# A change to a kernel

A Trainium2 kernel in Tile for eight cores. Each change is traced through the code before it is run; then its result is given, and at the end why.

## The reference

~~~python
import numpy as np
import jax
import jax.numpy as jnp
def _softmax(x, axis=-1):
    return jax.nn.softmax(x, axis=axis)
def _gelu(x):
    return jax.nn.gelu(x, approximate=True)
def _silu(x):
    return jax.nn.silu(x)
def _sigmoid(x):
    return jax.nn.sigmoid(x)
def _layernorm(x, axis=-1, eps=1e-05):
    m = jnp.mean(x, axis=axis, keepdims=True)
    v = jnp.var(x, axis=axis, keepdims=True)
    return (x - m) / jnp.sqrt(v + eps)
def _scatter_add(tgt, idx, src, axis=0):
    return tgt.at[idx].add(src)
def _segment_sum(src, seg, n):
    return jax.ops.segment_sum(src, seg, n)
kernel_name = 'mk_adj_preln_d1_adj_r2_d2340b'
def setup_float32(seed: int=0):
    np.random.seed(seed)
    _w = jnp.asarray
    def _rec_inputs():
        import jax
        import jax.numpy as jnp
        _gk = jax.random.key(0)
        x = -0.0005207 + 1.001 * jax.random.normal(jax.random.fold_in(_gk, 1), (8192, 128), jnp.float32)
        _a = jax.random.bernoulli(jax.random.fold_in(_gk, 2), 0.000244141, (8192, 8192))
        _a = jnp.logical_or(_a, jnp.swapaxes(_a, -1, -2))
        _a = jnp.logical_or(_a, jnp.eye(8192, dtype=bool))
        _af = _a.astype(jnp.float32)
        _af = _af * jax.random.uniform(jax.random.fold_in(_gk, 3), (8192, 8192), jnp.float32, 0.05, 1)
        adj = _af
        return (x, adj)
    x, adj = _rec_inputs()
    def _L0_gnn_setup():
        import jax, jax.numpy as jnp
        import numpy as np
        N = 4096
        D_IN = 128
        D_OUT = 128
        key = jax.random.key(0)
        k1, k2, k3 = jax.random.split(key, 3)
        x = jax.random.normal(k1, (N, D_IN), dtype=jnp.float32)
        adj = jax.random.uniform(k2, (N, N), dtype=jnp.float32)
        W = jax.random.normal(k3, (D_OUT, D_IN), dtype=jnp.float32) * (1.0 / np.sqrt(D_IN))
        return {'x': x, 'adj': adj, 'W': W}
    _L0_gnn_all = _L0_gnn_setup()
    _L0_gnn_in = {k: v for k, v in _L0_gnn_all.items() if k in ('W',)}
    del _L0_gnn_all
    return {'x': x, 'adj': adj, 'L0_gnn_W': _L0_gnn_in['W']}
def reference_float32(x, adj, L0_gnn_W):
    import jax
    import jax.numpy as jnp
    def _L0_gnn_ref(x, adj, W):
        import jax, jax.numpy as jnp
        import numpy as np
        N = 4096
        D_IN = 128
        D_OUT = 128
        A_hat = adj + jnp.eye(adj.shape[0], dtype=adj.dtype)
        d_inv_sqrt = jnp.sum(A_hat, axis=1) ** (-0.5)
        A_norm = d_inv_sqrt[:, None] * A_hat * d_inv_sqrt[None, :]
        support = x @ W.T
        out = A_norm @ support
        return jax.nn.relu(out)
    h = jnp.maximum(_layernorm(x, axis=-1), 0.0)
    x = x + _L0_gnn_ref(h, adj, L0_gnn_W)
    return x
_drawn_inputs = setup_float32
def setup_float32(seed=0):
    import zlib
    import numpy as np
    out = dict(_drawn_inputs(seed))
    spreads = {}
    factors = {}
    for name, (base, spread) in spreads.items():
        noise = np.random.default_rng([zlib.crc32(name.encode()), seed]).standard_normal(out[name].shape)
        drawn = base * np.exp(spread * noise) if base else spread * noise
        out[name] = jnp.asarray(drawn.astype(out[name].dtype))
    for name, factor in factors.items():
        out[name] = (out[name] * factor).astype(out[name].dtype)
    return out
def setup_inputs():
    return {k: jnp.asarray(v).astype(jnp.bfloat16) for k, v in setup_float32(0).items()}
def reference(**inputs):
    out = reference_float32(**{k: v.astype(jnp.float32) for k, v in inputs.items()})
    return jax.tree.map(lambda v: v.astype(jnp.bfloat16), out)
~~~

## The kernel

This version passes the check below.

~~~python
import concourse.bass as bass
from concourse import mybir
from concourse.masks import make_identity
F32 = mybir.dt.float32
BF = mybir.dt.bfloat16
U32 = mybir.dt.uint32
ACTF = mybir.ActivationFunctionType
ALU = mybir.AluOpType
ENG = mybir.EngineType
N = 8192
D = 128
R = 8
ROWS = N // R
NT = ROWS // 32
CA = 1600
EPS = 1e-5
UNITS = [2] * 15 + [1, 1]
LAG = 2
def input_shard_spec():
    s = ("core_a", "core_b", "hbm")
    return {"x": (s, None), "adj": (s, None)}
def kernel(tc, ins, outs):
    nc = tc.nc
    x, adj, w = ins["x"], ins["adj"], ins["L0_gnn_W"]
    out = outs[0]
    ne = len(UNITS)
    starts = [sum(UNITS[:e]) for e in range(ne)]
    unit_of = [e for e in range(ne) for _ in range(UNITS[e])]
    with (
        tc.sbuf_pool(name="big", bufs=1) as big,
        tc.psum_pool(name="ps", bufs=1) as ps,
        tc.psum_pool(name="ps2", bufs=2) as ps2,
    ):
        at = big.tile([128, NT, ROWS], U32, name="at")
        h_all = big.tile([128, NT, 2, D], BF, name="h_all")
        xin = big.tile([128, 8, 2048], BF, name="xin")
        gath = xin[:, 0:4, :].rearrange("p t x -> p (t x)").rearrange("p (r f z) -> p r f z", r=R, f=2)
        d_in = [big.tile([128, UNITS[e], 2], F32, name=f"d_in{e}") for e in range(ne)]
        d_out = [big.tile([16, UNITS[e], 2], F32, name=f"d_out{e}") for e in range(ne)]
        d_sq = [big.tile([16, UNITS[e], 2], F32, name=f"d_sq{e}") for e in range(ne)]
        ident = big.tile([128, 128], F32, name="ident")
        identb = big.tile([128, 128], BF, name="identb")
        sel = big.tile([128, 32], F32, name="sel")
        zero = big.tile([128, 512], BF, name="zero")
        xs = big.tile([128, 16, D], BF, name="xs")
        hs = big.tile([128, 16, D], BF, name="hs")
        st = big.tile([128, 16, 6], F32, name="st")
        mv = big.tile([128, 16, 2], F32, name="mv")
        rs = big.tile([128, 16], F32, name="rs")
        nb = big.tile([128, 16], F32, name="nb")
        wsb = big.tile([128, D], BF, name="wsb")
        wt = big.tile([128, D], BF, name="wt")
        pa = big.tile([128, NT], F32, name="pa")
        pd = big.tile([128, NT], F32, name="pd")
        junk_a = big.tile([128, CA], BF, name="junk_a")
        junk_d = big.tile([128, (2048 - CA) // 2], BF, name="junk_d")
        d32 = big.tile([32, 32], F32, name="d32")
        d_nat = big.tile([128, 2, 4], F32, name="d_nat")
        dh_nat = big.tile([128, 8, D], BF, name="dh_nat")
        oT = big.tile([128, ROWS], BF, name="oT")
        yv = big.tile([128, 2, 512], F32, name="yv")
        o_sb = big.tile([128, 2, 512], BF, name="o_sb")
        acc = [ps.tile([128, 512], F32, name=f"acc{k}") for k in range(2)]
        with (
            tc.collective(
                replica_groups=[list(range(R))],
                shared_outs=[h_all[:], gath] + [t[:] for t in d_in],
                sems=ne + 3,
            ) as cc,
            tc.manual_schedule(),
        ):
            make_identity(nc, ident[:])
            xp = x.rearrange("(g c a e) d -> g a c (e d)", g=8, c=4, a=16)
            for g in range(8):
                nc.gpsimd.dma_start(
                    xs[16 * g : 16 * g + 16, 0:8, :].rearrange("a (c e) d -> a c (e d)", e=2), xp[g]
                )
            for f in range(2):
                nc.scalar.dma_start(
                    xs[:, 8 + 4 * f : 12 + 4 * f, :],
                    x[512 * f : 512 * f + 512].rearrange("(p u) d -> p u d", u=4),
                )
            nc.scalar.dma_start(wsb[:], w[:, :])
            nc.vector.memset(zero[:], 0.0)
            x_units = {}
            def load(u):
                xt = xin[:, 2 * (u % 4) : 2 * (u % 4) + 2, :]
                for q in range(4):
                    nc.sync.dma_start(
                        xt[32 * q : 32 * q + 32],
                        adj[64 * u : 64 * u + 64, 2048 * q : 2048 * q + 2048].rearrange(
                            "(t b) x -> b t x", b=32
                        ),
                    )
                x_units[u] = xt
            def group(t):
                xt = x_units[t // 2]
                v = xt[:, t % 2, :]
                nc.vector.transpose(
                    out=at[:, :, 32 * t : 32 * t + 32],
                    in_=v.bitcast(U32).rearrange("p (s c a) -> p c s a", s=2, a=16),
                )
                n = (2048 - CA) // 2
                nc.scalar.activation(
                    out=junk_a[:], in_=v[:, 0:CA], func=ACTF.Copy, accum_out=pa[:, t : t + 1]
                )
                nc.vector.scalar_tensor_tensor(
                    out=junk_d[:],
                    in0=v[:, CA : CA + n],
                    scalar=1.0,
                    in1=v[:, CA + n : 2048],
                    op0=ALU.mult,
                    op1=ALU.add,
                    accum_out=pd[:, t : t + 1],
                )
            def layernorm(lo):
                for k in range(lo, lo + 8):
                    nc.vector.bn_stats(out=st[:, k, :], in_=xs[:, k, :])
                for k in range(lo, lo + 8):
                    nc.vector.bn_aggr(out=mv[:, k, :], in_=st[:, k, :])
                s = slice(lo, lo + 8)
                nc.vector.tensor_scalar(
                    out=rs[:, s], in0=mv[:, s, 1], scalar1=EPS, scalar2=None, op0=ALU.add
                )
                nc.scalar.activation(out=rs[:, s], in_=rs[:, s], func=ACTF.Sqrt)
                nc.vector.reciprocal(out=rs[:, s], in_=rs[:, s])
                nc.vector.scalar_tensor_tensor(
                    out=nb[:, s], in0=mv[:, s, 0], scalar=-1.0, in1=rs[:, s], op0=ALU.mult, op1=ALU.mult
                )
                for k in range(lo, lo + 8):
                    nc.gpsimd.tensor_scalar(
                        out=hs[:, k, :],
                        in0=xs[:, k, :],
                        scalar1=rs[:, k : k + 1],
                        scalar2=nb[:, k : k + 1],
                        op0=ALU.mult,
                        op1=ALU.add,
                    )
                nc.vector.tensor_scalar(
                    out=hs[:, s, :], in0=hs[:, s, :], scalar1=0.0, scalar2=None, op0=ALU.max
                )
            rowsum_ps = {}
            def combine(e):
                p = ps2.tile([16, UNITS[e], 2], F32, name="comb")
                s = slice(starts[e], starts[e] + UNITS[e])
                for par in range(2):
                    for k, part in enumerate((pa, pd)):
                        nc.tensor.matmul(
                            p[:, :, par], lhsT=sel[:, par::2], rhs=part[:, s], start=k == 0, stop=k == 1
                        )
                rowsum_ps[e] = p
            def invsqrt(e):
                nc.scalar.activation(out=d_sq[e][:], in_=rowsum_ps[e][:], func=ACTF.Sqrt, bias=1.0)
                nc.vector.reciprocal(out=d_out[e][:], in_=d_sq[e][:])
            def send_d(e):
                inc = cc.remote_dma_broadcast_einops(
                    d_in[e][:].rearrange("p t e -> p (t e)"),
                    d_out[e][:].rearrange("p t e -> p (t e)"),
                    remote_sem=cc.sems[e],
                    repeat="R a f -> S (R a) f",
                )
                cc.wait_inc(cc.sems[e], inc, acquire=[d_in[e][:]])
            def scale(e):
                s, n = starts[e], UNITS[e]
                if e >= ne - 2:
                    for k in range(n):
                        for par in range(2):
                            hv = h_all[:, s + k, par, :]
                            nc.vector.tensor_scalar(
                                out=hv, in0=hv, scalar1=d_in[e][:, k, par : par + 1], scalar2=None, op0=ALU.mult
                            )
                else:
                    hv = h_all[:, s : s + n].rearrange("p t e d -> p (t e) d")
                    dv = d_in[e][:].rearrange("p t e -> p (t e)").unsqueeze(2)
                    nc.gpsimd.tensor_tensor(
                        out=hv, in0=hv, in1=dv.to_broadcast([128, 2 * n, D]), op=ALU.mult
                    )
            atb = at[:].rearrange("p c i -> p (c i)").bitcast(BF).rearrange("p (c i e) -> p c e i", c=NT, e=2)
            def mm(c, par, i0, i1, stop=False):
                while i0 < i1:
                    bank = i0 // 512
                    hi = min(i1, 512 * bank + 512)
                    nc.tensor.matmul(
                        acc[bank][:, i0 - 512 * bank : hi - 512 * bank],
                        lhsT=h_all[:, c, par, :],
                        rhs=atb[:, c, par, i0:hi],
                        start=False,
                        stop=stop,
                        skip_group_check=True,
                    )
                    i0 = hi
            done = [[False] * ne for _ in range(ne)]
            def main(je, ie, i_bank=None, stop=False):
                blocks = [b for b in range(ie + 1) if not done[je][b]]
                if not blocks:
                    return
                runs = []
                for b in blocks:
                    lo, hi = 32 * starts[b], 32 * (starts[b] + UNITS[b])
                    if runs and runs[-1][1] == lo:
                        runs[-1][1] = hi
                    else:
                        runs.append([lo, hi])
                    done[je][b] = True
                for k in range(UNITS[je]):
                    for par in range(2):
                        for lo, hi in runs:
                            mm(starts[je] + k, par, lo, hi)
            for u in range(4):
                load(u)
            nc.gpsimd.tensor_copy(identb[:], ident[:])
            nc.gpsimd.tensor_add(sel[:], ident[:, 0:32], ident[:, 32:64])
            nc.gpsimd.tensor_add(sel[:], sel[:], ident[:, 64:96])
            nc.gpsimd.tensor_add(sel[:], sel[:], ident[:, 96:128])
            wps = ps2.tile([128, D], BF, name="wps")
            nc.tensor.transpose(wps[:], wsb[:], identb[:])
            for k in range(2):
                nc.tensor.matmul(acc[k][:], lhsT=zero[:, 0:128], rhs=zero[:], start=True, stop=False, skip_group_check=True)
            pending = None
            for t in range(NT):
                e = unit_of[t]
                group(t)
                if t % 2 == 1 and t // 2 + 4 < NT // 2:
                    load(t // 2 + 4)
                if t == 0:
                    nc.vector.tensor_copy(wt[:], wps[:])
                if t == 1:
                    layernorm(0)
                    inc = cc.remote_dma_broadcast_einops(
                        h_all[:].rearrange("p c e d -> p (c e d)"),
                        hs[:, 0:8, :].rearrange("p k d -> p (k d)"),
                        remote_sem=cc.sems[ne],
                        repeat="R (g a) f -> S (R a) (g f)",
                        sizes={"g": 8, "a": 16},
                    )
                    cc.wait_inc(cc.sems[ne], inc, acquire=[h_all[:]])
                if t == 8:
                    layernorm(8)
                if pending is not None:
                    invsqrt(pending)
                    send_d(pending)
                    if pending - 1 >= 0:
                        scale(pending - 1)
                    pending = None
                if t == starts[e] + UNITS[e] - 1:
                    combine(e)
                    last = e == ne - 1
                    if last:
                        invsqrt(e)
                        send_d(e)
                    else:
                        pending = e
                    if e >= LAG:
                        main(e - LAG, e)
                        if e % 2 == 1 or last:
                            for je in range(e - LAG):
                                main(je, e)
            dps = ps2.tile([32, 32], F32, name="comb")
            nc.tensor.matmul(dps[:], lhsT=pa[:], rhs=sel[:], start=True, stop=False)
            nc.tensor.matmul(dps[:], lhsT=pd[:], rhs=sel[:], start=False, stop=True)
            nc.scalar.activation(out=d32[:], in_=dps[:], func=ACTF.Sqrt, bias=1.0)
            nc.vector.reciprocal(out=d32[:], in_=d32[:])
            for f in range(2):
                nc.scalar.dma_start(
                    d_nat[:, f, :], d32[16 * f : 16 * f + 16, :]
                )
            scale(ne - 2)
            main(ne - 2, ne - 1)
            nc.gpsimd.tensor_tensor(
                out=dh_nat[:],
                in0=hs[:, 8:16, :],
                in1=d_nat[:].rearrange("p f u -> p (f u)").unsqueeze(2).to_broadcast([128, 8, D]),
                op=ALU.mult,
            )
            for f in range(2):
                for u in range(4):
                    nc.tensor.matmul(
                        acc[f][:, u::4],
                        lhsT=dh_nat[:, 4 * f + u, :],
                        rhs=identb[:],
                        start=False,
                        stop=False,
                        skip_group_check=True,
                    )
            scale(ne - 1)
            for f in range(2):
                k0 = starts[ne - 1]
                for k in range(UNITS[ne - 1]):
                    for par in range(2):
                        mm(k0 + k, par, 512 * f, 512 * f + 512, stop=(k == UNITS[ne - 1] - 1 and par == 1))
                if f == 0:
                    nc.scalar.copy(out=oT[:, 0:512], in_=acc[0][:])
                else:
                    nc.vector.tensor_copy(oT[:, 512:1024], acc[1][:])
            for f in range(2):
                y = ps.tile([128, 4, D], F32, name=f"y{f}")
                for u in range(4):
                    nc.tensor.matmul(
                        y[:, u, :], lhsT=oT[:, 512 * f + u : 512 * f + 512 : 4], rhs=wt[:], start=u == 0, stop=u == 3,
                        skip_group_check=True,
                    )
                yf = yv[:, f, :].rearrange("p (u d) -> p u d", u=4)
                nc.vector.tensor_tensor(
                    out=yf, in0=y[:], in1=d_nat[:, f, :].unsqueeze(2).to_broadcast([128, 4, D]), op=ALU.mult
                )
                nc.vector.scalar_tensor_tensor(
                    out=o_sb[:, f, :],
                    in0=yv[:, f, :],
                    scalar=0.0,
                    in1=xs[:, 8 + 4 * f : 12 + 4 * f, :].rearrange("p u d -> p (u d)"),
                    op0=ALU.max,
                    op1=ALU.add,
                )
                inc = cc.remote_dma_broadcast_einops(
                    gath[:, :, f, :],
                    o_sb[:, f, :],
                    remote_sem=cc.sems[ne + 1 + f],
                    repeat="R p f -> S p R f",
                )
                cc.wait_inc(cc.sems[ne + 1 + f], inc, acquire=[gath[:, :, f, :]])
            for f in range(2):
                nc.sync.dma_start(
                    out.rearrange("(r f p u) d -> f p r (u d)", r=R, f=2, u=4)[f], gath[:, :, f, :]
                )
~~~

## The check

Each version is built for the chip and then run in the instruction-level simulator with its race detector on. The run must end, and the outputs must be finite and agree with the reference within bounds. A version can fail by a data race, a semaphore race, a deadlock, NaN or inf, wrong values, a read of memory that it has not written, or a refusal by the build. The simulator fills memory that was never written with NaN and refuses most reads of bytes that still belong to an earlier tile. Tile gives a tile its slot at its first write; tiles of one tag take their slots in the order in which the code first writes them, while other ready work may be reordered; a deadlock over slots is found when the kernel is built.

## Change 1, to the kernel above

~~~diff
--- before.py
+++ after.py
@@ -12,9 +12,9 @@
 R = 8
 ROWS = N // R
 NT = ROWS // 32
-CA = 1600
+CA = 1664
 EPS = 1e-5
-UNITS = [2] * 15 + [1, 1]
+UNITS = [4, 4] + [2] * 11 + [1, 1]
 LAG = 2
 def input_shard_spec():
     s = ("core_a", "core_b", "hbm")
@@ -33,8 +33,8 @@
     ):
         at = big.tile([128, NT, ROWS], U32, name="at")
         h_all = big.tile([128, NT, 2, D], BF, name="h_all")
-        xin = big.tile([128, 8, 2048], BF, name="xin")
-        gath = xin[:, 0:4, :].rearrange("p t x -> p (t x)").rearrange("p (r f z) -> p r f z", r=R, f=2)
+        xin = [big.tile([128, 4, 2048], BF, name=f"xin{k}") for k in range(2)]
+        gath = xin[1][:].rearrange("p t x -> p (t x)").rearrange("p (r f z) -> p r f z", r=R, f=2)
         d_in = [big.tile([128, UNITS[e], 2], F32, name=f"d_in{e}") for e in range(ne)]
         d_out = [big.tile([16, UNITS[e], 2], F32, name=f"d_out{e}") for e in range(ne)]
         d_sq = [big.tile([16, UNITS[e], 2], F32, name=f"d_sq{e}") for e in range(ne)]
@@ -42,24 +42,27 @@
         identb = big.tile([128, 128], BF, name="identb")
         sel = big.tile([128, 32], F32, name="sel")
         zero = big.tile([128, 512], BF, name="zero")
-        xs = big.tile([128, 16, D], BF, name="xs")
-        hs = big.tile([128, 16, D], BF, name="hs")
-        st = big.tile([128, 16, 6], F32, name="st")
-        mv = big.tile([128, 16, 2], F32, name="mv")
-        rs = big.tile([128, 16], F32, name="rs")
-        nb = big.tile([128, 16], F32, name="nb")
+        xp = big.tile([128, 8, D], BF, name="xp")
+        xn = big.tile([128, 2, 4 * D], BF, name="xn")
+        hs = big.tile([128, 8, D], BF, name="hs")
+        st = big.tile([128, 8, 6], F32, name="st")
+        mv = big.tile([128, 8, 2], F32, name="mv")
+        rs = big.tile([128, 8], F32, name="rs")
+        nb = big.tile([128, 8], F32, name="nb")
+        hT = big.tile([128, ROWS], BF, name="hT")
+        hw = big.tile([128, 8, D], BF, name="hw")
         wsb = big.tile([128, D], BF, name="wsb")
         wt = big.tile([128, D], BF, name="wt")
         pa = big.tile([128, NT], F32, name="pa")
         pd = big.tile([128, NT], F32, name="pd")
         junk_a = big.tile([128, CA], BF, name="junk_a")
-        junk_d = big.tile([128, (2048 - CA) // 2], BF, name="junk_d")
-        d32 = big.tile([32, 32], F32, name="d32")
+        junk_d = big.tile([128, 1024], BF, name="junk_d")
+        d32 = big.tile([16, 2, 32], F32, name="d32")
         d_nat = big.tile([128, 2, 4], F32, name="d_nat")
-        dh_nat = big.tile([128, 8, D], BF, name="dh_nat")
         oT = big.tile([128, ROWS], BF, name="oT")
         yv = big.tile([128, 2, 512], F32, name="yv")
         o_sb = big.tile([128, 2, 512], BF, name="o_sb")
+        y = [ps.tile([128, 4, D], F32, name=f"y{k}") for k in range(2)]
         acc = [ps.tile([128, 512], F32, name=f"acc{k}") for k in range(2)]
         with (
             tc.collective(
@@ -70,75 +73,66 @@
             tc.manual_schedule(),
         ):
             make_identity(nc, ident[:])
-            xp = x.rearrange("(g c a e) d -> g a c (e d)", g=8, c=4, a=16)
-            for g in range(8):
-                nc.gpsimd.dma_start(
-                    xs[16 * g : 16 * g + 16, 0:8, :].rearrange("a (c e) d -> a c (e d)", e=2), xp[g]
-                )
-            for f in range(2):
-                nc.scalar.dma_start(
-                    xs[:, 8 + 4 * f : 12 + 4 * f, :],
-                    x[512 * f : 512 * f + 512].rearrange("(p u) d -> p u d", u=4),
-                )
+            xv = x.rearrange("(g c a e) d -> c g a (e d)", g=8, c=4, a=16)
+            for c in range(4):
+                nc.scalar.dma_start(xp[:, 2 * c : 2 * c + 2, :].rearrange("p e d -> p (e d)"), xv[c])
             nc.scalar.dma_start(wsb[:], w[:, :])
             nc.vector.memset(zero[:], 0.0)
-            x_units = {}
-            def load(u):
-                xt = xin[:, 2 * (u % 4) : 2 * (u % 4) + 2, :]
+            def slot(t):
+                return xin[(t // 4) % 2][:, t % 4, :]
+            def load(t0, n):
+                xt = xin[(t0 // 4) % 2][:, t0 % 4 : t0 % 4 + n, :]
                 for q in range(4):
                     nc.sync.dma_start(
                         xt[32 * q : 32 * q + 32],
-                        adj[64 * u : 64 * u + 64, 2048 * q : 2048 * q + 2048].rearrange(
+                        adj[32 * t0 : 32 * t0 + 32 * n, 2048 * q : 2048 * q + 2048].rearrange(
                             "(t b) x -> b t x", b=32
                         ),
                     )
-                x_units[u] = xt
-            def group(t):
-                xt = x_units[t // 2]
-                v = xt[:, t % 2, :]
-                nc.vector.transpose(
-                    out=at[:, :, 32 * t : 32 * t + 32],
-                    in_=v.bitcast(U32).rearrange("p (s c a) -> p c s a", s=2, a=16),
-                )
-                n = (2048 - CA) // 2
+            def sums(t, ca):
+                v = slot(t)
+                n = (2048 - ca) // 2
                 nc.scalar.activation(
-                    out=junk_a[:], in_=v[:, 0:CA], func=ACTF.Copy, accum_out=pa[:, t : t + 1]
+                    out=junk_a[:, 0:ca], in_=v[:, 0:ca], func=ACTF.Copy, accum_out=pa[:, t : t + 1]
                 )
                 nc.vector.scalar_tensor_tensor(
-                    out=junk_d[:],
-                    in0=v[:, CA : CA + n],
+                    out=junk_d[:, 0:n],
+                    in0=v[:, ca : ca + n],
                     scalar=1.0,
-                    in1=v[:, CA + n : 2048],
+                    in1=v[:, ca + n : 2048],
                     op0=ALU.mult,
                     op1=ALU.add,
                     accum_out=pd[:, t : t + 1],
                 )
-            def layernorm(lo):
-                for k in range(lo, lo + 8):
-                    nc.vector.bn_stats(out=st[:, k, :], in_=xs[:, k, :])
-                for k in range(lo, lo + 8):
+            def flip(t):
+                nc.vector.transpose(
+                    out=at[:, :, 32 * t : 32 * t + 32],
+                    in_=slot(t).bitcast(U32).rearrange("p (s c a) -> p c s a", s=2, a=16),
+                )
+            def layernorm():
+                for k in range(8):
+                    nc.vector.bn_stats(out=st[:, k, :], in_=xp[:, k, :])
+                for k in range(8):
                     nc.vector.bn_aggr(out=mv[:, k, :], in_=st[:, k, :])
-                s = slice(lo, lo + 8)
                 nc.vector.tensor_scalar(
-                    out=rs[:, s], in0=mv[:, s, 1], scalar1=EPS, scalar2=None, op0=ALU.add
-                )
-                nc.scalar.activation(out=rs[:, s], in_=rs[:, s], func=ACTF.Sqrt)
-                nc.vector.reciprocal(out=rs[:, s], in_=rs[:, s])
+                    out=rs[:], in0=mv[:, :, 1], scalar1=EPS, scalar2=None, op0=ALU.add
+                )
+                nc.scalar.activation(out=rs[:], in_=rs[:], func=ACTF.Sqrt)
+                nc.vector.reciprocal(out=rs[:], in_=rs[:])
                 nc.vector.scalar_tensor_tensor(
-                    out=nb[:, s], in0=mv[:, s, 0], scalar=-1.0, in1=rs[:, s], op0=ALU.mult, op1=ALU.mult
-                )
-                for k in range(lo, lo + 8):
-                    nc.gpsimd.tensor_scalar(
+                    out=nb[:], in0=mv[:, :, 0], scalar=-1.0, in1=rs[:], op0=ALU.mult, op1=ALU.mult
+                )
+                for k in range(8):
+                    eng = nc.gpsimd if k < 2 else nc.vector
+                    eng.tensor_scalar(
                         out=hs[:, k, :],
-                        in0=xs[:, k, :],
+                        in0=xp[:, k, :],
                         scalar1=rs[:, k : k + 1],
                         scalar2=nb[:, k : k + 1],
                         op0=ALU.mult,
                         op1=ALU.add,
                     )
-                nc.vector.tensor_scalar(
-                    out=hs[:, s, :], in0=hs[:, s, :], scalar1=0.0, scalar2=None, op0=ALU.max
-                )
+                nc.vector.tensor_scalar(out=hs[:], in0=hs[:], scalar1=0.0, scalar2=None, op0=ALU.max)
             rowsum_ps = {}
             def combine(e):
                 p = ps2.tile([16, UNITS[e], 2], F32, name="comb")
@@ -206,116 +200,139 @@
                     for par in range(2):
                         for lo, hi in runs:
                             mm(starts[je] + k, par, lo, hi)
-            for u in range(4):
-                load(u)
+            def own_degrees(f, eng):
+                dps = ps2.tile([16, 32], F32, name="comb")
+                s = slice(16 * f, 16 * f + 16)
+                nc.tensor.matmul(dps[:], lhsT=pa[:, s], rhs=sel[:], start=True, stop=False)
+                nc.tensor.matmul(dps[:], lhsT=pd[:, s], rhs=sel[:], start=False, stop=True)
+                nc.scalar.activation(out=d32[:, f, :], in_=dps[:], func=ACTF.Sqrt, bias=1.0)
+                nc.vector.reciprocal(out=d32[:, f, :], in_=d32[:, f, :])
+                eng.dma_start(d_nat[:, f, :], d32[:, f, :])
+            def self_term(f):
+                hv = hw[:, 4 * f : 4 * f + 4, :]
+                nc.gpsimd.tensor_tensor(
+                    out=hv, in0=hv, in1=d_nat[:, f, :].unsqueeze(2).to_broadcast([128, 4, D]), op=ALU.mult
+                )
+                nc.tensor.matmul(
+                    y[f][:], lhsT=identb[:], rhs=hv, start=True, stop=False, skip_group_check=True
+                )
+            nc.scalar.activation(out=rs[0:1, 0:1], in_=zero[0:1, 0:1], func=ACTF.Sqrt)
+            load(0, 1)
+            load(1, 1)
+            for t in (2, 4, 6):
+                load(t, 2)
             nc.gpsimd.tensor_copy(identb[:], ident[:])
             nc.gpsimd.tensor_add(sel[:], ident[:, 0:32], ident[:, 32:64])
             nc.gpsimd.tensor_add(sel[:], sel[:], ident[:, 64:96])
             nc.gpsimd.tensor_add(sel[:], sel[:], ident[:, 96:128])
-            wps = ps2.tile([128, D], BF, name="wps")
-            nc.tensor.transpose(wps[:], wsb[:], identb[:])
+            tp = ps.tile([128, 8, 128], BF, name="tp")
+            nc.tensor.transpose(tp[:, 0, :], wsb[:], identb[:])
             for k in range(2):
                 nc.tensor.matmul(acc[k][:], lhsT=zero[:, 0:128], rhs=zero[:], start=True, stop=False, skip_group_check=True)
+            layernorm()
+            nc.vector.tensor_copy(wt[:], tp[:, 0, :])
+            inc = cc.remote_dma_broadcast_einops(
+                h_all[:].rearrange("p c e d -> p (c e d)"),
+                hs[:].rearrange("p k d -> p (k d)"),
+                remote_sem=cc.sems[ne],
+                repeat="R (g a) f -> S (R a) (g f)",
+                sizes={"g": 8, "a": 16},
+            )
+            cc.wait_inc(cc.sems[ne], inc, acquire=[h_all[:]])
+            for k in range(8):
+                nc.tensor.transpose(tp[:, k, :], hs[:, k, :], identb[:])
             pending = None
             for t in range(NT):
                 e = unit_of[t]
-                group(t)
-                if t % 2 == 1 and t // 2 + 4 < NT // 2:
-                    load(t // 2 + 4)
-                if t == 0:
-                    nc.vector.tensor_copy(wt[:], wps[:])
-                if t == 1:
-                    layernorm(0)
-                    inc = cc.remote_dma_broadcast_einops(
-                        h_all[:].rearrange("p c e d -> p (c e d)"),
-                        hs[:, 0:8, :].rearrange("p k d -> p (k d)"),
-                        remote_sem=cc.sems[ne],
-                        repeat="R (g a) f -> S (R a) (g f)",
-                        sizes={"g": 8, "a": 16},
-                    )
-                    cc.wait_inc(cc.sems[ne], inc, acquire=[h_all[:]])
-                if t == 8:
-                    layernorm(8)
+                if t < NT - 1:
+                    sums(t, CA)
+                    flip(t)
+                else:
+                    sums(t, 1024)
+                if t == 3:
+                    hv = hT[:].rearrange("p (g c a z) -> p c g a z", g=8, c=4, a=16)
+                    for c in range(4):
+                        nc.scalar.copy(
+                            out=hv[:, c], in_=tp[:, 2 * c : 2 * c + 2, :].rearrange("p z (g a) -> p g a z", g=8)
+                        )
+                    for f in range(2):
+                        for u in range(4):
+                            nc.tensor.matmul(
+                                y[f][:, u, :],
+                                lhsT=hT[:, 512 * f + u : 512 * f + 512 : 4],
+                                rhs=wt[:],
+                                start=u == 0,
+                                stop=u == 3,
+                                skip_group_check=True,
+                            )
+                        nc.scalar.copy(out=hw[:, 4 * f : 4 * f + 4, :], in_=y[f][:])
+                if t % 2 == 1 and t + 8 < NT:
+                    load(t + 7, 2)
                 if pending is not None:
                     invsqrt(pending)
                     send_d(pending)
                     if pending - 1 >= 0:
                         scale(pending - 1)
                     pending = None
+                if t == 18:
+                    own_degrees(0, nc.gpsimd)
+                if t == 22:
+                    self_term(0)
+                if t == NT - 2:
+                    for f in range(2):
+                        nc.sync.dma_start(
+                            xn[:, f, :], x[512 * f : 512 * f + 512].rearrange("(p u) d -> p (u d)", u=4)
+                        )
                 if t == starts[e] + UNITS[e] - 1:
                     combine(e)
                     last = e == ne - 1
                     if last:
                         invsqrt(e)
                         send_d(e)
+                        own_degrees(1, nc.sync)
+                        flip(t)
                     else:
                         pending = e
                     if e >= LAG:
-                        main(e - LAG, e)
-                        if e % 2 == 1 or last:
-                            for je in range(e - LAG):
-                                main(je, e)
-            dps = ps2.tile([32, 32], F32, name="comb")
-            nc.tensor.matmul(dps[:], lhsT=pa[:], rhs=sel[:], start=True, stop=False)
-            nc.tensor.matmul(dps[:], lhsT=pd[:], rhs=sel[:], start=False, stop=True)
-            nc.scalar.activation(out=d32[:], in_=dps[:], func=ACTF.Sqrt, bias=1.0)
-            nc.vector.reciprocal(out=d32[:], in_=d32[:])
-            for f in range(2):
-                nc.scalar.dma_start(
-                    d_nat[:, f, :], d32[16 * f : 16 * f + 16, :]
-                )
+                        for je in range(e - LAG, -1, -1):
+                            main(je, e)
             scale(ne - 2)
             main(ne - 2, ne - 1)
-            nc.gpsimd.tensor_tensor(
-                out=dh_nat[:],
-                in0=hs[:, 8:16, :],
-                in1=d_nat[:].rearrange("p f u -> p (f u)").unsqueeze(2).to_broadcast([128, 8, D]),
-                op=ALU.mult,
-            )
-            for f in range(2):
-                for u in range(4):
-                    nc.tensor.matmul(
-                        acc[f][:, u::4],
-                        lhsT=dh_nat[:, 4 * f + u, :],
-                        rhs=identb[:],
-                        start=False,
-                        stop=False,
-                        skip_group_check=True,
-                    )
+            self_term(1)
             scale(ne - 1)
             for f in range(2):
                 k0 = starts[ne - 1]
                 for k in range(UNITS[ne - 1]):
                     for par in range(2):
                         mm(k0 + k, par, 512 * f, 512 * f + 512, stop=(k == UNITS[ne - 1] - 1 and par == 1))
-                if f == 0:
-                    nc.scalar.copy(out=oT[:, 0:512], in_=acc[0][:])
-                else:
-                    nc.vector.tensor_copy(oT[:, 512:1024], acc[1][:])
             for f in range(2):
-                y = ps.tile([128, 4, D], F32, name=f"y{f}")
+                o = 512 * f
+                nc.scalar.copy(out=oT[:, o : o + 256], in_=acc[f][:, 0:256])
+                nc.vector.tensor_copy(oT[:, o + 256 : o + 512], acc[f][:, 256:512])
                 for u in range(4):
                     nc.tensor.matmul(
-                        y[:, u, :], lhsT=oT[:, 512 * f + u : 512 * f + 512 : 4], rhs=wt[:], start=u == 0, stop=u == 3,
+                        y[f][:, u, :], lhsT=oT[:, o + u : o + 512 : 4], rhs=wt[:], start=False, stop=u == 3,
                         skip_group_check=True,
                     )
-                yf = yv[:, f, :].rearrange("p (u d) -> p u d", u=4)
-                nc.vector.tensor_tensor(
-                    out=yf, in0=y[:], in1=d_nat[:, f, :].unsqueeze(2).to_broadcast([128, 4, D]), op=ALU.mult
-                )
-                nc.vector.scalar_tensor_tensor(
-                    out=o_sb[:, f, :],
-                    in0=yv[:, f, :],
-                    scalar=0.0,
-                    in1=xs[:, 8 + 4 * f : 12 + 4 * f, :].rearrange("p u d -> p (u d)"),
-                    op0=ALU.max,
-                    op1=ALU.add,
-                )
+                if f == 0:
+                    for u in range(4):
+                        nc.scalar.activation(
+                            out=yv[:, f, 128 * u : 128 * u + 128], in_=y[f][:, u, :], func=ACTF.Relu,
+                            scale=d_nat[:, f, u : u + 1],
+                        )
+                    nc.vector.tensor_tensor(out=o_sb[:, f, :], in0=yv[:, f, :], in1=xn[:, f, :], op=ALU.add)
+                else:
+                    nc.vector.tensor_tensor(
+                        out=yv[:, f, :].rearrange("p (u d) -> p u d", u=4),
+                        in0=y[f][:],
+                        in1=d_nat[:, f, :].unsqueeze(2).to_broadcast([128, 4, D]),
+                        op=ALU.mult,
+                    )
+                    nc.vector.scalar_tensor_tensor(
+                        out=o_sb[:, f, :], in0=yv[:, f, :], scalar=0.0, in1=xn[:, f, :], op0=ALU.max, op1=ALU.add
+                    )
                 inc = cc.remote_dma_broadcast_einops(
-                    gath[:, :, f, :],
-                    o_sb[:, f, :],
-                    remote_sem=cc.sems[ne + 1 + f],
-                    repeat="R p f -> S p R f",
+                    gath[:, :, f, :], o_sb[:, f, :], remote_sem=cc.sems[ne + 1 + f], repeat="R p f -> S p R f"
                 )
                 cc.wait_inc(cc.sems[ne + 1 + f], inc, acquire=[gath[:, :, f, :]])
             for f in range(2):
~~~

### Trace

1. The diff, hunk by hunk.
 - Constants: `CA` becomes 1664. `UNITS` becomes [4,4]+[2]*11+[1,1], so `ne` = 15.
 - Buffers: `xin` becomes two tiles of four slots, and `gath` is a view of `xin[1]`. `xs` splits into `xp` and `xn`. `hs`, `st`, `mv`, `rs`, `nb` halve. `hT` and `hw` are new, `dh_nat` goes, and `junk_d` and `d32` are reshaped. `y` is allocated early.
 - Loads: `xp` arrives in four scalar DMAs, `load(t0, n)` counts groups, and `group` splits into `sums` and `flip`. `layernorm` runs once, partly on gpsimd.
 - New helpers: `own_degrees(f, eng)` (tag `comb`) and `self_term(f)` (PSUM `y[f]`).
 - Prologue: a Sqrt warm-up on `rs`. One PSUM tile `tp` replaces `wps`. The `hs` broadcast leaves the loop.
 - Loop: projection at t=3, degrees at t=18 and 31, self terms at t=22 and after the loop. At t=31 `flip` follows `send_d`. Every end of a unit from e=2 runs all older `main` calls.
 - Tail: `oT` is copied by two engines, `y` accumulates, and f=0 uses Relu with a scale.

2. SBUF bytes per partition. `at` 131072, `h_all` 16384 and `xin` 32768 make 180224. The identity, selector and zero tiles add 1920. `xp`, `xn`, `hs` add 6144, and the statistics 320. `hT` and `hw` add 4096, the weights 512, `pa` and `pd` 256. The junk tiles add 3328+2048, `d32` and `d_nat` 288, and the output tiles 8192. That gives 207328. The 45 small `d_*` tiles at 32 bytes add 1440, making 208768. The Trainium skill's SBUF page leaves about 208 KiB, so about 4,000 bytes remain.

3. PSUM. `y0`, `y1`, `acc0`, `acc1` and `tp` (8·128·2 = 2048 bytes) take five banks, and `comb` takes two. Seven of eight are used.

4. Units and loads. The units sum to 8+22+2 = 32. The prologue loads 0, 1, 2-3, 4-5, 6-7. At t=1 `load(8,2)` refills `xin[0]` slots 0-1 after both were flipped, and at t=23 `load(30,2)` refills `xin[1]` slots 2-3 after t=22 and 23. All 32 groups arrive. `sums` at 1664 leaves n = 192, and at 1024 leaves n = 512, both inside `junk_d`.

5. Is the input placement of `xp` right? `xv[c]` has shape [8,16,256] for a destination [128,256]. The element order is (g, a), (e, d), equal to partition 16g+a. The reshape of 16×32 into 128×4 in the degree DMA likewise keeps its flat order. The row is 128g+32c+2a+e, which is what `hT`'s "(g c a z)" view expects from `tp[:, 2c+z, 16g+a]`. The mapping holds.

6. Could `tp` lose data? `wt` is copied from `tp[:, 0, :]` in program order before the eight transposes overwrite it. Tile tracks that write after read. Each transpose writes whole even runs and clears only bits, so the earlier slices survive.

7. Accumulation in `y`. At t=3 u=0 starts the bank, and u=1..3 write disjoint columns whose bits are clear, so they overwrite. `hw` is copied out. `self_term` then writes all 512 columns with `start=True`, setting every bit. The tail's `start=False` matmuls add to it. The result is d_i·(Σ adj·d_j·h_j·W^T + d_i·h_i·W^T), as the reference asks. Relu with positive scale d_i is the same value.

8. The `comb` tag. At t=18 `invsqrt(6)` reads its tile before `own_degrees(0)` takes the other slot, and `combine(7)` follows at t=19. At t=31 the order is `invsqrt(13)`, `combine(14)`, `invsqrt(14)`, `own_degrees(1)`. Each tile's reader precedes reuse of its slot. Columns 0..15 of `pa` and `pd` are written by t=15, and columns 16..31 by `sums(31, 1024)`.

9. Scaling before `main`. The first case is t=8 `scale(0)`, t=9 `main(0, 2)`. A middle case is t=18 `scale(5)`, t=19 `main(5, 7)`. At t=30 `scale(11)` precedes `main(11, 13)`. At t=31 `scale(12)` precedes `main(12, 14)`, and `flip(31)` also precedes it. `done` covers each pair once, and the tail covers 13 and 14.

10. The two halves of `acc[f]` are read by ScalarE and VectorE in one bank. The skill's PSUM page says that even two reads collide there. They are accesses to one tile, and Tile serializes same-bank pairs of two engines within a tensor, so this closes. `xn` is loaded at t=30 before its readers. `wt`, `identb` and `d_nat` each have a writer first.

11. Remote writes into `gath`. Which groups last occupy that memory? `slot(t)` uses `xin[(t // 4) % 2]`. For t=28..31 the index is 7%2 = 1, the very tile that `gath = xin[1][:]...` views. Formerly `gath` was slots 0-3 of `xin`, last used by t=24..27, while t=28..31 lay in slots 4-7.

12. What can order peer Q's remote write after core P's last reads? Q sends `o_sb[:, 0, :]` only after finishing `acc[0]`. That needs `scale(14)`, hence `d_in[14]` from P, hence P's reciprocal in `invsqrt(14)`. Behind that reciprocal lie both parts of P's `sums(31)` and P's `flip(28)` to `flip(30)`, so those reads are ordered. `flip(31)` is not: the lines run `invsqrt(e)`, `send_d(e)`, `own_degrees(1, nc.sync)`, `flip(t)`. P's transpose reads `slot(31)` = `xin[1][:, 3, :]` after its degree is sent.

13. Is there any later message from P on which Q's f=0 send depends? The broadcasts are `hs`, the fifteen `d_out`, and the two results. P's own result follows its `flip(31)`, but Q sends its f=0 result without waiting for P's. `cc.wait_inc` with `acquire=[gath...]` orders P's later readers after arrival, not Q's write after P's earlier reader. Q's own flip is local and says nothing of P's. The printed lines contain no edge.

14. Do the bytes overlap? `gath` spans the whole 16384 bytes as (r, f, z) with 2048 bytes per r. Slot 3 is bytes 12288 to 16383, which hold r = 6 and 7, both f. So the f=0 results of cores 6 and 7 land in bytes that another core's `flip(31)` reads. The collective's handshake is not printed. Of the handshake, only a ready signal raised after P's last local use of `gath` would close this, and `shared_outs` is given once, when the block is entered, before any adjacency load.

15. Weighing. Space, banks, row mappings, accumulation and scaling all close. The one open place is the pair of `gath` on `xin[1]` and `flip(31)` placed after `send_d(14)`. The old layout ordered every reader of those bytes before the last degree was sent, and the new one leaves one reader outside. Typical timing may separate the accesses, but a race detector judges order. The forecast is an unordered remote write against a local VectorE read of SBUF, with the unseen ready handshake as the main chance of a pass.

Verdict before the run: it fails with a data race (chance of passing: 42 in 100).

### Result

The version failed with a data race.

~~~text
concourse.bass_interp.WorkerRaceCondition: Worker process crashed during simulation: 1 (exit code 1), 2 (exit code 1), 3 (exit code 1), 4 (exit code 1), 5 (exit code 1), 6 (exit code 1), 7 (exit code 1)
Worker 1 raised bass_rust.RaceCondition: Multi-core race on xin1_106: prior op issued by core 0, current op issued by core 7 (detected on core 0)
WRITE(xin1_106) without proper synchronization with prior op READ(xin1_106) which is core 0 DVE instruction #109, but this WRITE is only synchronized with core 0 DVE instructions through #107.
Prior Instruction I-1021 : DVE StreamTranspose out=[dt.uint32@at_103_set+992:[[32768, 128], [1024, 32], [1, 32]]] in=[dt.uint32@xin1_106_set+3072:[[4096, 128], [16, 32], [512, 2], [1, 16]]]  update:S[DVE_88]++1 layer=timed_kernel
Current Instruction I-1111 :  PL RemoteDMABroadcastHostgenTriggerAnt wait:S[DVE_88]>=115 out=[dt.bfloat16@xin1_106_set:[[8192, 128], [1024, 8], [1, 512]]] in=[dt.bfloat16@o_sb_175_set:[[1024, 128], [1, 512]]] contiguous_bytes=1024 remote_sem=117 remote_sem_name=collective_16_88 local_sem_update=SyncUpdate(sync_type='semaphore', id=132, ant_name='DMAHOSTGEN1_88', update_mode='sem-add-imm', update_value=16, update_reg=None) src_stride_d=0 src_stride_i=262144 src_stride_j=0 dst_stride_s=2048 dst_stride_i=262144 dst_stride_j=0 dim_i=128 dim_j=1 dst_shared=False cce=0 cce_dtype=0 replica_group_size [cut]
Prior Instruction Traceback:
File "kernel.py", line 293, in kernel
flip(t)
File "kernel.py", line 108, in flip
nc.vector.transpose(
Current Instruction Traceback:
File "kernel.py", line 334, in kernel
inc = cc.remote_dma_broadcast_einops(
~~~

## Trying a fix

Steps 11 to 14 found it: core 0's READ, DVE #109 at `+3072` words, is `flip(31)` on slot 3; core 7's `gath` WRITE is ordered only through #107. The repair moves `gath` to `xin[0]`, whose last readers precede `send_d(14)`, and keeps the late flip.

~~~diff
--- before.py
+++ after.py
@@ -35,5 +35,5 @@
         h_all = big.tile([128, NT, 2, D], BF, name="h_all")
         xin = [big.tile([128, 4, 2048], BF, name=f"xin{k}") for k in range(2)]
-        gath = xin[1][:].rearrange("p t x -> p (t x)").rearrange("p (r f z) -> p r f z", r=R, f=2)
+        gath = xin[0][:].rearrange("p t x -> p (t x)").rearrange("p (r f z) -> p r f z", r=R, f=2)
         d_in = [big.tile([128, UNITS[e], 2], F32, name=f"d_in{e}") for e in range(ne)]
         d_out = [big.tile([16, UNITS[e], 2], F32, name=f"d_out{e}") for e in range(ne)]
~~~

`xin[0]` last holds groups 24 to 27. Their flips precede `invsqrt(14)`'s reciprocal on VectorE, their ScalarE sums precede its Sqrt, and every peer's result needs that degree, so both `f` writes are ordered. Shape and space stay equal. The remaining risk is a fault in the result phase that the race hid, such as wrong values from the new self term; the row mapping and accumulation checks make that unlikely. Chance of passing: 90 in 100.

The patched version passed the check.

The run confirms that the fault is gone and that no second one lay behind it in the check; the patched version was not run on a chip. The patch cures the fault for both `f` broadcasts, since both write through `gath`. It gives up no part of the change: two `xin` tiles and the late `flip(31)` stay. The code shows no other receive buffer that needs the same mend.

## Why change 1 failed

A peer may write into this core's memory only after a message that this core sends behind its last earlier read or write of those bytes. `cc.wait_inc` orders this core's later accesses of its acquired buffers, so here it gives the peer no edge behind `flip(31)`. Before the change, `gath` covered slots last used by groups 24 to 27, and every flip preceded the last degree send.

Nothing printed shows, on a chip, the peer's write overtaking a flip queued two Vector instructions after #107.

The trace in hindsight. The forecast was right. Step 12 decided it by finding the one reader behind the last degree send; steps 11, 13 and 14 hold with it, on the moved alias, the absent later message and the shared bytes.

Step 14 left open the unprinted handshake, "The collective's handshake is not printed"; the failing run settles that it does not order this pair. The space total of 208768 bytes and the seven banks recount correctly, and the build got past both. The accumulation and mapping steps are borne out by the patched version, whose outputs agreed with the reference within bounds.

To carry over. When a change moves a receive buffer onto reused input slots or moves a reader after a send, list the last local reads and writes of those bytes. Check that each precedes a message the peer must receive before it writes there; an `acquire` on the receiving core does not give that order.
